# A change to a kernel

A Trainium2 kernel in Tile for eight cores. Each change is traced through the code before it is run; then its result is given, and at the end why.

## The inputs

From the reference program:

~~~python
kernel_name = 'mk_early_fusion_d1_tok_img1024_r4_171921'
~~~

The reference program's inputs, by name, type and shape, before any split over the cores:

~~~text
x: bfloat16 [16, 3, 112, 112]
txt: bfloat16 [16, 77, 256]
L0_tok_W: bfloat16 [256, 768]
L0_tok_b: bfloat16 [256]
L0_attn_W_attn: bfloat16 [3072, 256]
L0_attn_b_attn: bfloat16 [3072]
L0_attn_W_proj: bfloat16 [256, 1024]
L0_attn_b_proj: bfloat16 [256]
L0_ffn_in_proj_w: bfloat16 [4, 768, 256]
L0_ffn_in_proj_b: bfloat16 [4, 768]
L0_ffn_out_proj_w: bfloat16 [4, 256, 256]
L0_ffn_out_proj_b: bfloat16 [4, 256]
L0_ffn_ln1_w: bfloat16 [4, 256]
L0_ffn_ln1_b: bfloat16 [4, 256]
L0_ffn_lin1_w: bfloat16 [4, 1024, 256]
L0_ffn_lin1_b: bfloat16 [4, 1024]
L0_ffn_lin2_w: bfloat16 [4, 256, 1024]
L0_ffn_lin2_b: bfloat16 [4, 256]
L0_ffn_ln2_w: bfloat16 [4, 256]
L0_ffn_ln2_b: bfloat16 [4, 256]
L0_ffn_gate_w: bfloat16 [4, 256]
L0_ffn_gate_b: bfloat16 [4]
~~~

## The kernel

This version passes the check below. Parts that the changes do not touch are left out, as marked.

~~~python
from concourse import mybir
import concourse.bass as bass
from concourse.replica_groups import PhysicalAddress, get_dma_mask_from_physical, logical_to_physical_core_id
BF = mybir.dt.bfloat16
F32 = mybir.dt.float32
U32 = mybir.dt.uint32
ACT = mybir.ActivationFunctionType
OP = mybir.AluOpType
ET = mybir.EngineType
T = 126
EPS = 1e-5
GROUP = [list(range(8))]
PAIRS = ("core_a", "core_b")
ALL8 = PAIRS + ("hbm",)
def input_shard_spec():
    return {
        "x": (ALL8, None, None, None),
        "txt": (ALL8, None, None),
        "L0_attn_W_proj": (None, ALL8),
        "L0_ffn_in_proj_w": (PAIRS, "hbm", None),
        "L0_ffn_out_proj_w": (PAIRS, None, "hbm"),
        "L0_ffn_lin1_w": (PAIRS, "hbm", None),
        "L0_ffn_lin2_w": (PAIRS, None, "hbm"),
    }
PHASE = 8.52
PRIO = {
    "late": 4.44, "warm": 3040, "idle": 5547, "image": 1.52, "text": 1.74, "wtA": 3.37, "wtC": 1.17, "wtB": 4.89,
    "wa0": -4.37, "wa1": 11.62, "wa2": -4.92, "wa3": -2.17, "tables": -6.38, "sa": 4.65, "si": 11.59, "sl1": 6.65,
    "sl2": 3.6, "mask0": 2.71, "mask1": 0.77, "qk0": 2.57, "qk1": 7.49, "qk2": 7.98, "qk3": 0.51, "qk4": 5.75,
    "qk5": 8.25, "qk6": 7.45, "qk7": 3.11, "v00": 9.52, "v01": 9.81, "v10": 11.0, "v11": 16.28, "guard": 16.2,
    "s00": 4.85, "s01": 3.65, "s10": 8.03, "s11": 11.62, "e0a": 7.78, "e0b": 7.15, "e0c": 7.05, "e0d": 11.61,
    "e1a": 10.81, "e1b": 10.9, "e1c": 2.42, "e1d": 11.19, "e2a": 11.49, "e2b": 10.61, "e2c": 10.78, "e2d": 12.64,
    "e3a": 11.05, "e3b": 11.19, "e3c": 11.19, "e3d": 15.14, "attn0": 8.08, "proj0": 12.57, "x2T0": 6.04, "gate0": 7.86,
    "gw0": 7.34, "h20": -4.52, "acc0": 3.02, "attn1": 13.6, "proj1": 4.39, "x2T1": 1.71, "gate1": 1.82, "gw1": 6.64,
    "h21": 6.38, "acc1": 7.36, "hi": 6.32,
}
def idle(t, cols=0, fixed=True):
    c = Cost(t)
    c.cols = cols
    c.fixed = fixed
    return c
class Event:
    def __init__(self, t=None):
        self.t = t
def O(**c):
    return ("op", list(c.items()), False)
def N(**c):
    return ("op", list(c.items()), True)
class Cost(float):
    cols = None
    fixed = False
def pe(cols, n=1, dyn=0):
    c = Cost(max(cols / 1950.0, n * 0.03, dyn * 0.107))
    c.cols = cols
    return c
class Proc:
    def __init__(self, gen, prio, t):
        self.gen, self.prio, self.ready, self.pend, self.eng, self.req = gen, prio, t, t, None, None
class Sched:
    def __init__(self, banks, filler):
        self.t = {e: 0.0 for e in "PAVG"}
        self.t["P"] = 0.8
        self.filler = filler
        self.recent = []
        self.ticks = {}
        self.lead = 0
        self.warm = False
        self.free = [(0.0, i) for i in range(banks)]
        self.granted, self.held = [], {}
        self.procs = []
    def add(self, gen, prio=0, t=0.0):
        p = Proc(gen, prio, t)
        self.procs.append(p)
        self.step(p, None)
    def step(self, p, val):
        while True:
            try:
                r = p.gen.send(val)
            except StopIteration:
                self.procs.remove(p)
                return
            val = None
            if r[0] == "free":
                self.free += [(max(p.ready, p.pend), x if isinstance(x, int) else self.held.pop(id(x))) for x in r[1:]]
                self.free.sort()
            elif r[0] == "prio":
                p.prio = r[1]
            elif r[0] == "delay":
                p.ready += r[1]
            elif r[0] == "join":
                p.ready = max(p.ready, p.pend)
            elif r[0] == "set":
                r[1].t = max(p.ready, p.pend)
            elif r[0] == "add":
                self.add(r[1], p.prio if len(r) < 3 else r[2], max(p.ready, p.pend))
            else:
                p.req = r
                return
    def start(self, p):
        r = p.req
        if r[0] == "wait":
            return None if r[1].t is None else (max(p.ready, r[1].t), 0, None)
        if r[0] == "bank":
            return None if len(self.free) < r[1] else (max(p.ready, self.free[r[1] - 1][0]), 0, None)
        best = None
        for e, c in r[1]:
            lat = 0.0 if p.eng is None else 0.25 if p.eng == "P" and e != "P" else 0.02 if p.eng == e == "P" else 0.14
            s = max(self.t[e], p.ready + lat)
            if best is None or s + c < best[0] + best[1]:
                best = (s, c, e)
        return best
    def tick(self, t):
        return int((t + PHASE) / 3.413)
    def hot(self, t):
        return self.ticks.get(self.tick(t) - 1, 0) >= 3060
    def count(self, t, cols):
        k = self.tick(t)
        self.ticks[k] = self.ticks.get(k, 0) + cols
    def fill(self):
        t = self.t["P"]
        self.filler()
        self.recent.append((t, 512))
        self.count(t, 512)
        self.t["P"] = t + (0.27 if self.hot(t) else 0.43)
    def run(self):
        for _ in range(self.lead):
            self.fill()
        while self.procs:
            cand = [(self.start(p), p) for p in self.procs]
            cand = [(s, p) for s, p in cand if s is not None]
            assert cand, "nothing can run"
            lo = min(s[0] for s, _ in cand)
            s, p = min((x for x in cand if x[0][0] <= lo + 0.06), key=lambda x: (x[1].prio, x[0][0]))
            if s[1]:
                s, p = min((x for x in cand if x[0][1] and x[0][2] == s[2] and x[0][0] < s[0] + 0.5 * s[1]
                            and (x[1] is p or x[1].prio < p.prio - 0.3)), key=lambda x: (x[1].prio, x[0][0]))
            r = p.req
            if r[0] == "wait":
                p.ready = s[0]
                self.step(p, None)
            elif r[0] == "bank":
                p.ready = max(p.ready, self.free[r[1] - 1][0])
                self.granted = [x[1] for x in self.free[:r[1]]]
                del self.free[:r[1]]
                self.step(p, None)
            else:
                if s[2] == "P":
                    while s[0] - self.t["P"] > 0.3:
                        self.recent = [x for x in self.recent if x[0] > self.t["P"] - 3.4]
                        if sum(x[1] for x in self.recent) < PRIO["idle"]:
                            self.fill()
                        else:
                            self.t["P"] += 0.1
                    self.recent = [x for x in self.recent if x[0] > self.t["P"] - 3.4]
                    if self.warm and sum(x[1] for x in self.recent) < PRIO["warm"]:
                        self.fill()
                        s = (max(s[0], self.t["P"]), s[1], s[2])
                    c = getattr(s[1], "cols", None)
                    cols = s[1] * 1200 if c is None else c
                    self.recent.append((s[0], cols))
                    self.count(s[0], cols)
                    if not self.hot(s[0]) and isinstance(s[1], Cost) and not s[1].fixed:
                        s = (s[0], s[1] * 1.62, s[2])
                end = s[0] + s[1]
                self.t[s[2]] = end
                p.eng = s[2]
                if r[2]:
                    p.pend = max(p.pend, end)
                else:
                    p.ready = end
                self.step(p, s[2])
class K:
    def __init__(self, tc, ins, outs):
        self.tc, self.nc, self.ins, self.out = tc, tc.nc, ins, outs[0]
    def loads(self):
        nc, sb, ins = self.nc, self.sb, self.ins
        sp, ac = nc.sync.dma_start, nc.scalar.dma_start
        self.xA = xA = sb.tile([42, 16, 112], BF, name="xA")
        sp(out=xA[:], in_=ins["x"].rearrange("b c (g p) w -> (b c g) p w", p=16))
        self.wtok = wtok = sb.tile([128, 2, 768], BF, name="wtok")
        ac(out=wtok[:], in_=ins["L0_tok_W"].rearrange("(c p) k -> p c k", p=128))
        self.raw = raw = sb.tile([128, 16, 256], BF, name="raw")
        wv = ins["L0_attn_W_attn"].rearrange("(s m p) d -> p s m d", s=3, p=128)
        rv = raw[:].rearrange("p (s m) d -> p s m d", s=2)
        rows = self.rows1
        sp(out=self.tokb[0:1], in_=ins["L0_tok_b"].rearrange("(a d) -> a d", a=1))
        self.txt = txt = sb.tile([77, 2, 256], BF, name="txt")
        sp(out=txt[:], in_=ins["txt"].rearrange("b t d -> t b d"))
        sp(out=rv[:, 0, 0:2, :], in_=wv[:, 0, 0:2, :])
        ac(out=rv[:, 1, 0:2, :], in_=wv[:, 1, 0:2, :])
        sp(out=self.bt[0:16], in_=ins["L0_attn_b_attn"].rearrange("(m p) -> m p", p=128)[0:16])
        sp(out=rv[:, 0, 2:8, :], in_=wv[:, 0, 2:8, :])
        ac(out=rv[:, 1, 2:8, :], in_=wv[:, 1, 2:8, :])
        sa = sb.tile([128, 4, 128], BF, name="sh_a")
        sp(out=sa[:, 2:4, :], in_=ins["L0_attn_W_proj"].rearrange("(o p) d -> p o d", p=128))
        pid = nc.sync.partition_id()
        sp(out=sa[:, 0:2, :].rearrange("p k d -> p (k d)"), in_=ins["L0_attn_W_attn"][bass.ds(pid * 128 + 2048, 128), :])
        sp(out=rows[0:1, 512:1536], in_=ins["L0_attn_b_attn"].rearrange("(a d) -> a d", a=1)[:, 2048:3072])
        si = sb.tile([128, 8, 128], BF, name="sh_i")
        sp(out=si[:, 0:6, :].rearrange("p (o k) d -> p o (k d)", k=2),
           in_=ins["L0_ffn_in_proj_w"].rearrange("e (o p) d -> p (e o) d", p=128))
        sp(out=si[:, 6:8, :], in_=ins["L0_ffn_out_proj_w"].rearrange("e (o p) d -> p (e o) d", p=128))
        s1 = sb.tile([128, 8, 128], BF, name="sh_1")
        sp(out=s1[:].rearrange("p (o k) d -> p o (k d)", k=2),
           in_=ins["L0_ffn_lin1_w"].rearrange("e (o p) d -> p (e o) d", p=128))
        s2 = sb.tile([128, 8, 128], BF, name="sh_2")
        sp(out=s2[:].rearrange("p (o k) d -> p o (k d)", k=4),
           in_=ins["L0_ffn_lin2_w"].rearrange("e (o p) d -> p (e o) d", p=128))
        self.sh = [sa, si, s1, s2]
        sp(out=rows[0:1, 256:512], in_=ins["L0_attn_b_proj"].rearrange("(a d) -> a d", a=1))
        self.gw = gw = sb.tile([4, 256], BF, name="gw")
        sp(out=gw[:], in_=ins["L0_ffn_gate_w"][:, :])
        self.gb = gb = sb.tile([1, 4], BF, name="gb")
        sp(out=gb[:], in_=ins["L0_ffn_gate_b"].rearrange("(a e) -> a e", a=1))
    def late(self):
        nc, ins = self.nc, self.ins
        sp = nc.sync.dma_start
# ... lines 218 to 230 left out
    def consts(self):
        nc, sb = self.nc, self.sb
        g, v = nc.gpsimd, nc.vector
        def tile(shape, dt, name):
            t = sb.tile(shape, dt, name=name)
            setattr(self, name, t)
            return t
        def sel(t, pattern, op, fill, base, cm):
            g.affine_select(out=t, in_=t, pattern=pattern, compare_op=op, fill=fill, base=base, channel_multiplier=cm)
# ... lines 240 to 290 left out
        tmp = sb.tile([128, 4, 2], F32, name="partmp")
# ... lines 292 to 300 left out
        self.res = [sb.tile([128, 256], BF, name=f"res{b}") for b in range(2)]
# ... lines 302 to 313 left out
        tile([128, 4, 1024], BF, "wa")
        tile([128, 8, 512], BF, "wa2")
        tile([128, 8], F32, "gT")
        tile([1, 4], F32, "gbf")
    def mm(self, shape=(128, 512), dt=F32):
        bank = self.S.granted.pop(0)
        t = self.ps.tile(list(shape), dt, name="mm", tag=f"mm{bank}")
        self.S.held[id(t)] = bank
        self.keepalive.append(t)
        return t
    def cp(self, e, out, in_):
        if e == "A":
            self.nc.scalar.copy(out=out, in_=in_)
        elif e == "V":
            self.nc.vector.tensor_copy(out=out, in_=in_)
        else:
            self.nc.gpsimd.tensor_copy(out=out, in_=in_)
    def mul(self, *a, **k):
        self.nc.tensor.matmul(*a, **k)
    def tr(self, out, in_):
        n = in_.partition_size()
        self.nc.tensor.transpose(out, in_, self.idb[0:n, 0:n])
    def sel(self, r, n):
        return self.idb[:, r:r + n].unsqueeze(2).to_broadcast([128, n, T])
    def wblock(self, blocks, out, ev):
        n = len(blocks)
        yield ("bank", 1)
        pt = self.mm((128, 1024), BF)
        for i in range(0, n, 4):
            yield O(P=pe(128, 1) * min(4, n - i))
            for j in range(i, min(n, i + 4)):
                self.tr(pt[:, j * 128:j * 128 + 128], blocks[j])
        e = yield O(V=0.6 * n / 8, A=0.9 * n / 8)
        self.cp(e, out, pt[:, 0:n * 128])
        yield ("free", pt)
        yield ("set", ev)
    def share(self, idx, order, name):
# ... lines 351 to 353 left out
        every = self.wa2 if name == "a" else self.sb.tile([128, 8, n], BF, name=f"w_{name}")
# ... lines 355 to 366 left out
    def image(self):
        nc, sb = self.nc, self.sb
        yield ("wait", self.dma["x"])
        xB = sb.tile([42, 2, 7, 128], BF, name="xB")
        for h, e, lo, hi in ((0, "A", 0, 5), (1, "V", 0, 7), (0, "V", 5, 7)):
            yield N(**{e: (0.12 if e == "A" else 0.077) * (hi - lo) + 0.03})
            self.cp(e, xB[:, h, lo:hi].rearrange("j w (p i) -> j w p i", i=16),
                    self.xA[:, h * 8:h * 8 + 8, lo * 16:hi * 16].rearrange("j p (w i) -> j w p i", i=16))
        yield ("join",)
        yield ("add", self.late(), PRIO["late"])
        yield ("bank", 2)
        px = [self.mm((128, 7, 42), BF) for _ in range(2)]
# ... lines 379 to 397 left out
        xn = sb.tile([98, 256], BF, name="xni")
        yield from self.norm(ph[:], xn[:])
        self.hi = sb.tile([98, 256], BF, name="hi")
        def keep():
            yield O(A=0.28)
            nc.scalar.copy(out=self.hi[:], in_=ph[:])
            yield ("free", ph)
        yield ("add", keep(), PRIO["hi"])
        yield ("bank", 1)
        pt = self.mm((128, 2, 98), BF)
# ... lines 408 to 414 left out
    def text(self):
        nc, sb, w = self.nc, self.sb, self.work
        yield ("wait", self.dma["txt"])
        mv = w.tile([77, 2, 2], F32, name="mvt", bufs=1)
        for b in range(2):
            st = w.tile([T, 6], F32, name="st")
# ... lines 421 to 424 left out
        rs = w.tile([77, 2], F32, name="rst", bufs=1)
# ... lines 426 to 429 left out
        xn = sb.tile([77, 2, 256], BF, name="xnt")
# ... lines 431 to 444 left out
    def stats(self, src, cost=0.34):
        nc, w = self.nc, self.work
        n = src.partition_size()
        st = w.tile([T, 6], F32, name="st")
        yield O(V=cost)
        nc.vector.bn_stats(out=st[0:n], in_=src)
        mv = w.tile([T, 2], F32, name="mv")
        yield O(V=0.08)
        nc.vector.bn_aggr(out=mv[0:n], in_=st[0:n])
        rs = w.tile([T, 1], F32, name="rs")
# ... lines 455 to 459 left out
    def norm(self, src, dst):
        mv, rs = yield from self.stats(src)
        yield O(V=0.45)
        self.nc.vector.tensor_scalar(out=dst, in0=src, scalar1=mv[:, 0:1], scalar2=rs, op0=OP.subtract, op1=OP.mult)
    def tables(self):
        nc = self.nc
        yield ("wait", self.dma["g"])
# ... lines 467 to 496 left out
    def values(self, b, half):
# ... lines 498 to 504 left out
        for k in range(2):
            self.mul(pv[:], lhsT=self.hT[:, k, b, :], rhs=self.wa2[:, half * 4:half * 4 + 4, k * 128:k * 128 + 128],
                     start=False, stop=(k == 1))
        e = yield O(V=0.6, A=0.48)
# ... lines 509 to 511 left out
    def mask(self, b):
        nc, sb, w = self.nc, self.sb, self.work
        yield ("wait", self.ev["qk0"])
        yield ("bank", 1)
        pb = self.mm((T, 2, T))
        yield O(P=0.2)
        self.mul(pb[:, 0, :], lhsT=self.qk_[0:64, 0, 0, b, :], rhs=self.qk_[0:64, 0, 1, b, :], start=True, stop=True)
        s0 = w.tile([T, T], F32, name="s0", bufs=2)
# ... lines 520 to 524 left out
        wk = w.tile([T, T], F32, name="wk", bufs=2)
        yield O(V=0.2)
        nc.vector.scalar_tensor_tensor(out=wk[:], in0=ff, scalar=-1.0, in1=self.neg[:], op0=OP.mult, op1=OP.add)
        ec = w.tile([T, T], F32, name="ec", bufs=2)
        yield N(A=0.3)
        nc.scalar.activation(out=ec[:], in_=ff, func=ACT.Exp, scale=-1.0)
        nff = sb.tile([T, T], F32, name=f"nff{b}")
# ... lines 532 to 535 left out
        m8 = w.tile([T, 8], F32, name="m8", bufs=2)
# ... lines 537 to 541 left out
        keep = sb.tile([T, T], F32, name=f"keep{b}")
        yield O(V=0.2)
        nc.vector.scalar_tensor_tensor(out=keep[:], in0=wk[:], scalar=-2e38, in1=self.dg[:], op0=OP.is_lt, op1=OP.max)
        m = w.tile([T, T], BF, name="m", bufs=2)
# ... lines 546 to 552 left out
        mT = self.mT[b] = sb.tile([T, T], BF, name=f"mT{b}")
# ... lines 554 to 557 left out
    def scores(self, b, g):
# ... lines 559 to 570 left out
        s = [self.mm((T, 4, T)) for _ in range(2)]
        yield O(P=idle(0.55, 504, False))
        for c in range(4):
            for r in range(2):
# ... lines 575 to 590 left out
    def safe_p(self, out, qk, scale, bias):
# ... lines 592 to 599 left out
        t = w.tile([T, 4, T], F32, name="sf_t", bufs=1)
        mx = w.tile([T, 4], F32, name="sf_m", bufs=1)
# ... lines 602 to 610 left out
        p = w.tile([T, 4, T], BF, name="sf_p", bufs=1)
# ... lines 612 to 619 left out
    def attn(self, b):
        nc, w = self.nc, self.work
        pT = self.pT[b]
        yn = w.tile([T, 16, 64], BF, name="yn", tag="f")
# ... lines 624 to 626 left out
        def scale(h0, n, py):
            rz = self.rz[:, b * 16 + h0:b * 16 + h0 + n]
            yield O(V=0.09)
            nc.vector.reciprocal(out=rz, in_=py[:, :, 64])
            yield O(V=0.34)
            nc.vector.tensor_tensor(out=yn[:, h0:h0 + n, :], in0=py[:, :, 0:64],
                                    in1=rz.unsqueeze(2).to_broadcast([T, n, 64]), op=OP.mult)
            yield ("free", py)
            yield ("set", done[h0 // 4])
# ... lines 636 to 649 left out
        yT = w.tile([128, 8, T], BF, name="yT", tag="f")
# ... lines 651 to 655 left out
        self.mul(po[:], lhsT=self.shift[:], rhs=self.txt[:, b, :], start=False, stop=False)
        self.mul(po[:], lhsT=self.shI[:, b, :], rhs=self.hi[:], start=False, stop=False)
        yield O(P=pe(1024))
        for c in range(8):
# ... lines 660 to 665 left out
        for c in range(8):
            if c % 4 == 0:
                yield O(P=pe(4 * 256))
            self.mul(po[:], lhsT=yT[:, c, :], rhs=self.wa2[:, c, 256:512], start=False, stop=(c == 7))
        yield ("set", self.ev[f"po{b}"])
        h2 = self.h2[:, b, :]
        kept = Event()
        def keep():
            yield O(A=0.28)
            nc.scalar.copy(out=h2, in_=po[:])
            yield ("set", kept)
            yield ("set", self.ev[f"h2{b}"])
        yield ("add", keep(), PRIO[f"h2{b}"])
        st = w.tile([T, 6], F32, name="st")
        yield O(V=0.34)
        nc.vector.bn_stats(out=st[:], in_=po[:])
        mv = w.tile([T, 2], F32, name="mv")
        yield O(V=0.08)
        nc.vector.bn_aggr(out=mv[:], in_=st[:])
        nm = w.tile([T, 1], F32, name="nm", bufs=2)
        yield N(V=0.08)
        nc.vector.tensor_scalar(out=nm[:], in0=mv[:, 0:1], scalar1=-1.0, scalar2=None, op0=OP.mult)
        rs = w.tile([T, 1], F32, name="rs")
# ... lines 689 to 694 left out
        xb = w.tile([T, 256], BF, name="xb", bufs=2)
# ... lines 696 to 708 left out
    def gate(self, b, nm, rs, kept):
# ... lines 710 to 712 left out
        ps = self.mm((128, 16))
        yield O(P=idle(0.6))
        for k in range(2):
            self.mul(ps[:, k:k + 1], lhsT=self.h2[:, b, k * 128:k * 128 + 128], rhs=rs[:], start=True, stop=False)
            self.mul(ps[:, k:k + 1], lhsT=nm[:].to_broadcast([T, 128]), rhs=rs[:], start=False, stop=True)
        xm = w.tile([128, 2], F32, name="xm", bufs=2)
        yield O(V=0.08)
        nc.vector.tensor_scalar(out=xm[:], in0=ps[:, 0:2], scalar1=1.0 / T, scalar2=None, op0=OP.mult)
        yield O(P=idle(0.4))
        for k in range(2):
            self.mul(ps[0:1, 4:8], lhsT=xm[:, k:k + 1], rhs=self.gT[:, k * 4:k * 4 + 4], start=(k == 0), stop=(k == 1))
        lg = w.tile([1, 8], F32, name="lg", bufs=2)
        nc.gpsimd.memset(lg[:, 4:8], -1e30)
        yield O(V=0.08)
        nc.vector.tensor_tensor(out=lg[:, 0:4], in0=ps[0:1, 4:8], in1=self.gbf[:], op=OP.add)
        mx = w.tile([1, 8], F32, name="mx", bufs=2)
        ix = self.ix[b]
        yield O(V=0.16)
        nc.vector.max_with_indices(out_max=mx[:], out_indices=ix[:], in_=lg[:])
        yield ("add", self.gatew(b, mx, ps), PRIO[f"gw{b}"])
        self.S.warm = not self.safe
        yield O(P=idle(1.9))
        self.exp_of[b] = [nc.values_load(ix[0:1, s:s + 1], engines=[ET.PE], min_val=0, max_val=3,
                                         skip_runtime_bounds_check_because="index of the largest of four") for s in range(2)]
        yield ("set", self.ev[f"e{b}"])
        offs = [nc.values_load(ix[0:1, s:s + 1], engines=[ET.SP], min_val=0, max_val=3,
                               skip_runtime_bounds_check_because="index of the largest of four") * 2048 for s in range(2)]
        for s in range(2):
            for i, src in enumerate((self.wl1, self.wl2)):
                nc.sync.dma_start(out=self.own[b * 2 + s][:, i * 2048:i * 2048 + 2048], in_=src[:, bass.ds(offs[s], 2048)])
            yield ("set", self.ev[f"w{b * 2 + s}"])
    def gatew(self, b, mx, ps):
        nc, sb, w = self.nc, self.sb, self.work
        ng = w.tile([1, 1], F32, name="ng", bufs=2)
        yield O(V=0.08)
        nc.vector.tensor_scalar(out=ng[:], in0=mx[:, 0:1], scalar1=-1.0, scalar2=None, op0=OP.mult)
        ge = w.tile([1, 4], F32, name="ge", bufs=2)
        gs = w.tile([1, 1], F32, name="gs", bufs=2)
        yield O(A=0.3)
        nc.scalar.activation(out=ge[:], in_=mx[:, 0:4], func=ACT.Exp, bias=ng[:], accum_out=gs[:])
        yield O(V=0.08)
        nc.vector.reciprocal(out=gs[:], in_=gs[:])
        yield O(V=0.14)
        nc.vector.tensor_scalar(out=ge[:, 0:2], in0=ge[:, 0:2], scalar1=gs[:], scalar2=None, op0=OP.mult)
        yield O(P=idle(0.45))
        self.mul(ps[:, 8:10], lhsT=self.onesf[:], rhs=ge[:, 0:2], start=True, stop=True)
        gv = self.gv[b]
        yield O(V=0.08)
        nc.vector.tensor_copy(out=gv[:], in_=ps[:, 8:10])
        yield ("free", ps)
        gl = w.tile([128, 2, T], BF, name="gl", bufs=2)
        for s in range(2):
            yield O(V=0.2)
            nc.vector.tensor_scalar(out=gl[:, s, :], in0=self.esel[:, 3, :], scalar1=gv[:, s:s + 1], scalar2=None, op0=OP.mult)
        yield ("wait", self.ev[f"e{b}"])
        yield ("prio", PRIO[f"acc{b}"])
        yield ("bank", 1)
        pa = self.mm((T, 256))
        yield O(P=0.45)
        for s in range(2):
            self.mul(pa[:], lhsT=gl[:, s, :], rhs=self.erows[:, bass.ds(self.exp_of[b][s] * 256, 256)], start=(s == 0), stop=(s == 1))
        yield ("wait", self.ev[f"h2{b}"])
        yield O(V=0.38)
        nc.vector.tensor_tensor(out=self.acc[:, b, :], in0=pa[:], in1=self.h2[:, b, :], op=OP.add)
        yield ("free", pa)
        yield ("set", self.ev[f"acc{b}"])
    def expert(self, b, slot):
        nc, sb, w = self.nc, self.sb, self.work
        yield ("wait", self.ev[f"x2T{b}"])
        yield ("wait", self.ev[f"e{b}"])
        rank = b * 2 + slot
        e = self.exp_of[b][slot]
        base = e * 2048
        xT = self.x2T[:, b]
        tab = self.etab[:].rearrange("p e f -> p (e f)")[:, bass.ds(e * 128, 128)]
        row = self.erows[:, bass.ds(e * 256, 256)]
        yield ("bank", 2)
        pq = self.mm((128, 512))
        pk = self.mm((128, 512))
        pqv = pq[:, 0:2 * T].rearrange("p (c t) -> p c t", c=2)
        pkv = pk[:, 0:2 * T].rearrange("p (c t) -> p c t", c=2)
        def proj(dst, m):
            for k in range(2):
                o = m // 3 * 1024 + k * 384 + m % 3 * 128
                self.mul(dst, lhsT=self.wi[:, bass.ds(base + o, 128)], rhs=xT[:, k, :], start=(m >= 2 and k == 0), stop=(k == 1),
                         skip_group_check=True)
        yield O(P=pe(504, 4, 4))
        for m in (2, 3):
            proj(pkv[:, m - 2, :], m)
        yield O(P=pe(756, 5, 5))
        self.mul(pqv, lhsT=tab, rhs=self.sel(0, 2), start=True, stop=True)
        for m in (0, 1):
            proj(pqv[:, m, :], m)
        self.mul(pq[:, 256:268], lhsT=tab, rhs=self.idb[:, 8:20], start=True, stop=True)
        qm = w.tile([128, 2, 2, T], BF, name="qm")
        kT = w.tile([128, 2, T], BF, name="kf")
        nw = self.nw[b * 2 + slot] = w.tile([128, 12], F32, name="nw")
        yield ("add", self.keys(b, slot, kT, pk, pkv, row, base))
        eng = yield O(A=0.72, V=0.78)
        for p in range(2):
            if eng == "A":
                nc.scalar.activation(out=qm[:, p], in_=pqv, func=ACT.Identity, scale=self.par[:, p:p + 1])
            else:
                nc.vector.tensor_scalar(out=qm[:, p], in0=pqv, scalar1=self.par[:, p:p + 1], scalar2=None, op0=OP.mult)
        yield ("wait", self.ev[f"k{b * 2 + slot}"])
        def cols():
            yield O(**{eng: 0.1})
            self.cp(eng, nw[:], pq[:, 256:268])
            yield ("free", pq)
        yield ("add", cols())
        yield ("prio", PRIO[f"e{rank}b"])
        pT = w.tile([T, 4, 4, T], BF, name="pT")
        for half in range(2):
            if self.safe:
                for r in (half * 2, half * 2 + 1):
                    rr = slice(r * 32, r * 32 + 32)
                    yield from self.safe_p(pT[:, r], [(qm[rr, i % 2, i // 2, :], kT[rr, i // 2, :]) for i in range(4)], 0.25, None)
                yield ("set", self.ev[f"f{b * 2 + slot}{half}"])
                continue
            yield ("bank", 2)
            s = [self.mm((T, 4, T)) for _ in range(2)]
            yield O(P=idle(0.36, 252, False))
            for c in range(2):
                for r in range(2):
                    rr = slice((half * 2 + r) * 32, (half * 2 + r) * 32 + 32)
                    self.mul(s[r][:, c * 2:c * 2 + 2, :], lhsT=kT[rr, c, :], rhs=qm[rr, :, c, :], start=True, stop=True)
            yield ("add", self.exps(pT, half, s, b * 2 + slot))
        for half in range(2):
            yield ("wait", self.ev[f"f{b * 2 + slot}{half}"])
        yield ("wait", self.ev[f"fv{b * 2 + slot}"])
        yield ("prio", PRIO[f"e{rank}c"])
        v = self.vF[:, b * 2 + slot]
        yield ("bank", 1)
        po = self.mm((T, 16, 17))
        yield O(P=idle(1.0, 272, False))
        for r in range(4):
            for c in range(2):
                for p in range(2):
                    h = c * 8 + r * 2 + p
                    self.mul(po[:, h, :], lhsT=pT[:, r, c * 2 + p, :], rhs=v[:, h, :], start=True, stop=True)
        i0 = 32 + (b * 2 + slot) * 16
        rz = self.rz[:, i0:i0 + 16]
        yield O(V=0.1)
        nc.vector.reciprocal(out=rz, in_=po[:, :, 16])
        yield ("set", self.ev[f"z{b * 2 + slot}"])
        on = w.tile([T, 16, 16], BF, name="on")
        yield O(V=0.36)
        nc.vector.tensor_tensor(out=on[:], in0=po[:, :, 0:16], in1=rz.unsqueeze(2).to_broadcast([T, 16, 16]), op=OP.mult)
        yield ("free", po)
        yield ("bank", 1)
        pt = self.mm((128, 2, T), BF)
        onf = on[:].rearrange("q h d -> q (h d)")
        yield O(P=0.25)
        for k in range(2):
            self.tr(pt[:, k, :], onf[:, k * 128:k * 128 + 128])
        oT = w.tile([128, 2, T], BF, name="oT")
        eng = yield O(A=0.27, V=0.25)
        self.cp(eng, oT[:], pt[:])
        yield ("free", pt)
        yield ("bank", 1)
        pr = self.mm((T, 256))
        yield O(P=pe(1024, 5, 3))
        self.mul(pr[:], lhsT=self.esel[:, 0, :], rhs=row, start=True, stop=False)
        for k in range(2):
            self.mul(pr[:, k * 128:k * 128 + 128], lhsT=xT[:, k, :], rhs=self.idb[:], start=False, stop=False)
        for k in range(2):
            self.mul(pr[:], lhsT=oT[:, k, :], rhs=self.wi[:, bass.ds(base + k * 1024 + 768, 256)], start=False, stop=(k == 1))
        yield ("set", self.ev[f"o{b * 2 + slot}"])
        n1 = w.tile([T, 256], BF, name="n1")
        yield from self.norm(pr[:], n1[:])
        yield ("free", pr)
        yield ("bank", 1)
        pt = self.mm((128, 512), BF)
        p1 = pt[:, 0:2 * T].rearrange("p (k t) -> p k t", k=2)
        yield O(P=0.25)
        for k in range(2):
            self.tr(p1[:, k, :], n1[:, k * 128:k * 128 + 128])
        x1 = w.tile([128, 2, T], BF, name="x1")
        nw = self.nw[b * 2 + slot]
        eng = yield O(V=0.52, A=0.69)
        for k in range(2):
            if eng == "A":
                nc.scalar.activation(out=x1[:, k, :], in_=p1[:, k, :], func=ACT.Identity, scale=nw[:, 8 + k:9 + k],
                                     bias=nw[:, 10 + k:11 + k])
            else:
                nc.vector.tensor_scalar(out=x1[:, k, :], in0=p1[:, k, :], scalar1=nw[:, 8 + k:9 + k], scalar2=nw[:, 10 + k:11 + k],
                                        op0=OP.mult, op1=OP.add)
        yield ("free", pt)
        yield ("prio", PRIO[f"e{rank}d"])
        lw = w.tile([T, 256], F32, name="lw", bufs=3)
        yield ("add", self.lnw(lw, row, b, slot))
        f = w.tile([128, 8, T], BF, name="f")
        own = self.own[b * 2 + slot]
        yield ("wait", self.ev[f"w{b * 2 + slot}"])
        for half in range(2):
            yield ("bank", 1)
            pf = self.mm((128, 4, T))
            for j in range(4):
                yield O(P=pe(2 * T, 2))
                for k in range(2):
                    o = half * 1024 + k * 512 + j * 128
                    self.mul(pf[:, j, :], lhsT=own[:, o:o + 128], rhs=x1[:, k, :], start=(k == 0), stop=(k == 1))
            yield ("add", self.relu(f, half, pf, b * 2 + slot))
        yield ("bank", 1)
        p2 = self.mm((T, 256))
        yield O(P=pe(512, 3, 1))
        self.mul(p2[:], lhsT=self.esel[:, 1, :], rhs=row, start=True, stop=False)
        for k in range(2):
            self.mul(p2[:, k * 128:k * 128 + 128], lhsT=x1[:, k, :], rhs=self.idb[:], start=False, stop=False)
        for half in range(2):
            yield ("wait", self.ev[f"r{b * 2 + slot}{half}"])
            yield O(P=pe(1024, 4))
            for c in range(half * 4, half * 4 + 4):
                self.mul(p2[:], lhsT=f[:, c, :], rhs=own[:, 2048 + c * 256:2304 + c * 256], start=False, stop=(c == 7))
        st = w.tile([T, 6], F32, name="st")
        yield O(V=0.34)
        nc.vector.bn_stats(out=st[:], in_=p2[:])
        mv = w.tile([T, 2], F32, name="mv")
        yield O(V=0.08)
        nc.vector.bn_aggr(out=mv[:], in_=st[:])
        rs = w.tile([T, 1], F32, name="rs")
        rt, tt = Event(), Event()
        def root():
            yield O(A=0.19)
            nc.scalar.activation(out=rs[:], in_=mv[:, 1:2], func=ACT.Ln, bias=self.eps[0:T, :])
            yield O(A=0.1)
            nc.scalar.activation(out=rs[:], in_=rs[:], func=ACT.Exp, scale=-0.5)
            yield ("set", rt)
        t = w.tile([T, 256], F32, name="t", bufs=3)
        def scale():
            yield ("wait", tt)
            yield ("wait", rt)
            yield ("wait", self.ev[f"a{b}" if slot else f"acc{b}"])
            dst = self.res[b][0:T, :] if slot else self.acc[:, b, :]
            yield O(V=0.4)
            nc.vector.scalar_tensor_tensor(out=dst, in0=t[:], scalar=rs[:], in1=self.acc[:, b, :], op0=OP.mult, op1=OP.add)
            yield ("set", self.ev[f"out{b}" if slot else f"a{b}"])
        yield ("add", root())
        yield ("add", scale())
        yield O(V=0.42)
        nc.vector.scalar_tensor_tensor(out=t[:], in0=p2[:], scalar=mv[:, 0:1], in1=lw[:], op0=OP.subtract, op1=OP.mult)
        yield ("free", p2)
        yield ("set", tt)
    def lnw(self, lw, row, b, slot):
        yield ("bank", 1)
        pl = self.mm((T, 256))
        yield O(P=pe(256, 1, 1))
        self.mul(pl[:], lhsT=self.esel[:, 4, :], rhs=row, start=True, stop=True)
        gate = self.gv[b][0:T, slot:slot + 1]
        eng = yield O(A=0.4, V=0.35)
        if eng == "A":
            self.nc.scalar.activation(out=lw[:], in_=pl[:], func=ACT.Identity, scale=gate)
        else:
            self.nc.vector.tensor_scalar(out=lw[:], in0=pl[:], scalar1=gate, scalar2=None, op0=OP.mult)
        yield ("free", pl)
    def exps(self, pT, half, s, i):
        for r in range(2):
            yield O(A=0.48)
            self.nc.scalar.activation(out=pT[:, half * 2 + r], in_=s[r][:], func=ACT.Exp, scale=0.25)
            yield ("free", s[r])
        yield ("set", self.ev[f"f{i}{half}"])
    def relu(self, f, half, pf, i):
        nc = self.nc
        nw = self.nw[i]
        eng = yield O(A=1.0, V=1.03)
        for j in range(4):
            c = half * 4 + j
            if eng == "A":
                nc.scalar.activation(out=f[:, c, :], in_=pf[:, j, :], func=ACT.Relu, bias=nw[:, c:c + 1])
            else:
                nc.vector.tensor_scalar(out=f[:, c, :], in0=pf[:, j, :], scalar1=nw[:, c:c + 1], scalar2=0.0, op0=OP.add, op1=OP.max)
        yield ("free", pf)
        yield ("set", self.ev[f"r{i}{half}"])
    def keys(self, b, slot, kT, pk, pkv, row, base):
        xT = self.x2T[:, b]
        i = b * 2 + slot
        pv = pk[0:T, 256:512]
        eng = yield O(A=0.27, V=0.33)
        self.cp(eng, kT[:], pkv)
        yield ("set", self.ev[f"k{i}"])
        yield O(P=pe(768, 3, 3))
        self.mul(pv, lhsT=self.esel[:, 2, :], rhs=row, start=True, stop=False)
        for k in range(2):
            self.mul(pv, lhsT=xT[:, k, :], rhs=self.wi[:, bass.ds(base + 1024 + k * 384 + 128, 256)], start=False, stop=(k == 1))
        v = self.vF[:, i]
        eng = yield O(V=0.35, A=0.28)
        self.cp(eng, v[:, :, 0:16], pv.rearrange("k (h d) -> k h d", d=16))
        yield ("free", pk)
        yield ("set", self.ev[f"fv{i}"])
    def body(self):
        sb = self.sb
        self.dma = {k: Event(t) for k, t in dict(x=2.63, wt=4.2, txt=4.1, w0=5.1, w1=7.3, sa=7.9, si=9.0, sl1=10.0, sl2=10.8, g=13.0).items()}
        names = ["hT", "tT", "wtA", "wtB", "wtC", "wv"] + [f"wa{i}" for i in range(4)] + [f"qk{i}" for i in range(8)]
        names += [f"{a}{b}" for a in ("v0", "v1", "m", "p0", "p1", "x2T", "e", "acc", "a", "po", "y", "h2", "out") for b in range(2)]
        names += [f"{a}{i}" for a in ("fv", "w", "z", "o", "k") for i in range(4)]
        names += [f"{a}{i}{h}" for a in "fr" for i in range(4) for h in range(2)]
        self.ev = {n: Event() for n in names}
        self.nff, self.mT, self.exp_of, self.nw = {}, {}, {}, {}
        self.ix = [self.sb.tile([1, 8], U32, name=f"ix{b}") for b in range(2)]
        self.gv = [self.sb.tile([128, 2], F32, name=f"gv{b}") for b in range(2)]
        self.safe = False
        self.pT = [self.work.tile([T, 2, 2, 4, T], BF, name="pT") for _ in range(2)]
        dummy = self.pw.tile([128, 512], F32, name="warm")
        def filler():
            self.mul(dummy[:], lhsT=self.wz[:, 0:128], rhs=self.wz[:], start=True, stop=True)
        flat = [self.raw[:].rearrange("p m d -> p (m d)"), self.wa[:].rearrange("p g d -> p (g d)"),
                self.sb.tile([128, 4096], BF, name="own2")[:], self.sb.tile([128, 4096], BF, name="own3")[:]]
        self.own = [flat[0], flat[1], flat[2], flat[3]]
        self.keepalive = []
        S = self.S = Sched(7, filler)
        S.lead = 7
        def after(d, gen):
            yield ("wait", self.dma[d])
            yield from gen
        S.add(self.image(), PRIO["image"])
        S.add(self.text(), PRIO["text"])
        wt = [self.wtok[:, i % 2, i // 2 * 128:i // 2 * 128 + 128] for i in range(12)]
        wT = self.wT[:].rearrange("p a b -> p (a b)")
        for i, n in enumerate(("wtA", "wtB", "wtC")):
            S.add(after("wt", self.wblock(wt[i * 4:i * 4 + 4], wT[:, i * 512:i * 512 + 512], self.ev[n])), PRIO[n])
        for g in range(4):
            blk = [self.raw[:, i * 8 + c, k * 128:k * 128 + 128] for c in (2 * g, 2 * g + 1) for i in range(2) for k in range(2)]
            S.add(after("w0" if g == 0 else "w1", self.wblock(blk, self.wa[:, g, :], self.ev[f"wa{g}"])), PRIO[f"wa{g}"])
        S.add(self.tables(), PRIO["tables"])
        for i, (order, name) in enumerate(([[0, 1, 2, 3], "a"], ([0, 2, 4, 1, 3, 5, 6, 7], "i"),
                                           ([0, 2, 4, 6, 1, 3, 5, 7], "l1"), ([0, 4, 1, 5, 2, 6, 3, 7], "l2"))):
            S.add(self.share(i, order, name), PRIO["s" + name])
        S.add(self.qk(0), PRIO["qk0"])
        for b in range(2):
            S.add(self.mask(b), PRIO[f"mask{b}"])
        for c in range(1, 8):
            S.add(self.qk(c), PRIO[f"qk{c}"])
        for b in range(2):
            for half in range(2):
                S.add(self.values(b, half), PRIO[f"v{b}{half}"])
        S.add(self.guard(), PRIO["guard"])
        self.layers(S)
        self.est = dict(S.t)
        print("EST", self.est, sorted((round(e.t, 1), n) for n, e in self.ev.items()))
    def layers(self, S):
        for b in range(2):
            for g in range(2):
                S.add(self.scores(b, g), PRIO[f"s{b}{g}"])
            S.add(self.attn(b), PRIO[f"attn{b}"])
        for i in range(4):
            if self.safe:
                S.run()
            S.add(self.expert(i // 2, i % 2), PRIO[f"e{i}a"])
        S.run()
    def guard(self):
        nc, sb = self.nc, self.sb
        ok = sb.tile([T, 104], F32, name="ok")
        def inside(src, c0, n, lo, hi):
            if lo is not None:
                yield O(V=0.13)
                nc.vector.tensor_scalar(out=ok[:, c0:c0 + n], in0=src, scalar1=lo, scalar2=None, op0=OP.is_ge)
                yield O(V=0.13)
                nc.vector.scalar_tensor_tensor(out=ok[:, c0:c0 + n], in0=src, scalar=hi, in1=ok[:, c0:c0 + n], op0=OP.is_le,
                                               op1=OP.mult)
            else:
                yield O(V=0.13)
                nc.vector.tensor_scalar(out=ok[:, c0:c0 + n], in0=src, scalar1=hi, scalar2=None, op0=OP.is_le)
        for i in range(4):
            yield ("wait", self.ev[f"z{i}"])
        yield from inside(self.rz[:, 0:32], 0, 32, 1e-16, 1e13)
        yield from inside(self.es[:], 96, 8, None, 1e13)
        yield from inside(self.rz[:, 32:96], 32, 64, 1e-30, 1e26)
        for i in range(4):
            yield ("wait", self.ev[f"o{i}"])
        yield ("bank", 1)
        pk = self.mm((128, 104))
        yield O(P=0.25)
        self.mul(pk[:], lhsT=self.onesT[:], rhs=ok[:], start=True, stop=True)
        mine = sb.tile([128, 1], F32, name="cnt")
        yield O(V=0.2)
        nc.vector.reduce_sum(out=mine[:], in_=pk[:], axis=mybir.AxisListType.X)
        yield ("free", pk)
        every = sb.tile([128, 8, 1], F32, name="cnts")
        with self.tc.collective(replica_groups=GROUP, shared_outs=[every[:]], sems=1, stream="guard") as cc:
            (recv,) = cc.sems
            cc.remote_dma_broadcast_einops(every[:], mine[:], remote_sem=recv, repeat="R p f -> S p R f")
            cc.wait_inc(recv, 16, acquire=[every[:]])
        self.cnts = every
    def fallback(self):
        nc = self.nc
        self.safe = True
        for e in self.ev.values():
            e.t = 0.0
        for n in [f"{a}{b}" for a in ("p0", "p1", "x2T", "e", "acc", "a", "po", "y", "h2", "out") for b in range(2)] + \
                [f"{a}{i}" for a in ("fv", "w", "z", "o", "k") for i in range(4)] + \
                [f"{a}{i}{h}" for a in "fr" for i in range(4) for h in range(2)]:
            self.ev[n].t = None
        for b in range(2):
            nff, keep = self.nff[b]
            nc.vector.tensor_tensor(out=keep[:], in0=keep[:], in1=self.cz[:], op=OP.mult)
            nc.vector.tensor_tensor(out=nff[:], in0=nff[:], in1=keep[:], op=OP.mult)
            nc.vector.tensor_scalar(out=keep[:], in0=keep[:], scalar1=-1.0, scalar2=1e30, op0=OP.add, op1=OP.mult)
            nc.vector.tensor_tensor(out=nff[:], in0=nff[:], in1=keep[:], op=OP.add)
        self.pT = [self.work.tile([T, 2, 2, 4, T], BF, name="pT") for _ in range(2)]
        self.S = Sched(7, lambda: None)
        self.layers(self.S)
    def run(self):
        nc, tc = self.nc, self.tc
        with tc.sbuf_pool(name="sb", bufs=1) as sb, tc.sbuf_pool(name="work", bufs=4) as work, \
                tc.psum_pool(name="ps", bufs=1) as ps, tc.psum_pool(name="pw", bufs=1) as pw:
            self.sb, self.work, self.ps, self.pw = sb, work, ps, pw
            with tc.manual_schedule(engines={ET.PE, ET.DVE, ET.Activation}):
                self.consts()
                self.loads()
                self.body()
                cnt = self.sb.tile([1, 1], F32, name="least")
                nc.vector.tensor_reduce(out=cnt[:], in_=self.cnts[0:1].rearrange("p r f -> p (r f)"), axis=mybir.AxisListType.X,
                                        op=OP.min)
                self.cnti = self.sb.tile([1, 1], U32, name="cnti")
# ... lines 1127 to 1145 left out
        slots, stores, held = [[], []], [[], []], [[], []]
# ... lines 1147 to 1170 left out
def kernel(tc, ins, outs):
    K(tc, ins, outs).run()
~~~

## The check

Each version is built for the chip and then run in the instruction-level simulator with its race detector on. The run must end, and the outputs must be finite and agree with the reference within bounds. A version can fail by a data race, a semaphore race, a deadlock, NaN or inf, wrong values, a read of memory that it has not written, or a refusal by the build. The simulator fills memory that was never written with NaN and refuses most reads of bytes that still belong to an earlier tile. Tile gives a tile its slot at its first write; tiles of one tag take their slots in the order in which the code first writes them, while other ready work may be reordered; a deadlock over slots is found when the kernel is built.

## Change 1, to the kernel above

~~~diff
--- before.py
+++ after.py
@@ -24,15 +24,15 @@
     }
 PHASE = 8.52
 PRIO = {
-    "late": 4.44, "warm": 3040, "idle": 5547, "image": 1.52, "text": 1.74, "wtA": 3.37, "wtC": 1.17, "wtB": 4.89,
-    "wa0": -4.37, "wa1": 11.62, "wa2": -4.92, "wa3": -2.17, "tables": -6.38, "sa": 4.65, "si": 11.59, "sl1": 6.65,
-    "sl2": 3.6, "mask0": 2.71, "mask1": 0.77, "qk0": 2.57, "qk1": 7.49, "qk2": 7.98, "qk3": 0.51, "qk4": 5.75,
-    "qk5": 8.25, "qk6": 7.45, "qk7": 3.11, "v00": 9.52, "v01": 9.81, "v10": 11.0, "v11": 16.28, "guard": 16.2,
-    "s00": 4.85, "s01": 3.65, "s10": 8.03, "s11": 11.62, "e0a": 7.78, "e0b": 7.15, "e0c": 7.05, "e0d": 11.61,
-    "e1a": 10.81, "e1b": 10.9, "e1c": 2.42, "e1d": 11.19, "e2a": 11.49, "e2b": 10.61, "e2c": 10.78, "e2d": 12.64,
-    "e3a": 11.05, "e3b": 11.19, "e3c": 11.19, "e3d": 15.14, "attn0": 8.08, "proj0": 12.57, "x2T0": 6.04, "gate0": 7.86,
-    "gw0": 7.34, "h20": -4.52, "acc0": 3.02, "attn1": 13.6, "proj1": 4.39, "x2T1": 1.71, "gate1": 1.82, "gw1": 6.64,
-    "h21": 6.38, "acc1": 7.36, "hi": 6.32,
+    "late": 7.66, "warm": 2855, "idle": 3981, "image": 0.95, "text": 7.01, "wtA": 10.55, "wtC": 5.3, "wtB": 2.96,
+    "wa0": 5.61, "wa1": 9.2, "wa2": -3.43, "wa3": -2.19, "tables": -5.93, "sa": 14.55, "si": 5.99, "sl1": 9.48,
+    "sl2": 2.67, "mask0": -3.44, "mask1": -6.16, "qk0": -9.92, "qk1": 5.65, "qk2": 7.66, "qk3": -5.14, "qk4": 7.67,
+    "qk5": 9.43, "qk6": 7.75, "qk7": -3.76, "v00": 12.79, "v01": 9.38, "v10": 14.85, "v11": 12.84, "guard": 12.46,
+    "s00": 4.38, "s01": -2.1, "s10": 9.74, "s11": 12.93, "e0a": 7.06, "e0b": 1.47, "e0c": 9.36, "e0d": 12.03,
+    "e1a": 10.31, "e1b": 25.71, "e1c": 4.81, "e1d": 9.49, "e2a": 15.79, "e2b": 9.89, "e2c": 0.37, "e2d": 4.93,
+    "e3a": 8.76, "e3b": 8.99, "e3c": 11.89, "e3d": 12.11, "attn0": 6.04, "proj0": 14.84, "x2T0": 3.43, "gate0": 10.55,
+    "gw0": 6.56, "h20": 4.93, "acc0": 5.35, "attn1": 16.11, "proj1": 1.46, "x2T1": 5.6, "gate1": 3.3, "gw1": 3.88,
+    "h21": 5.25, "acc1": -0.33, "hi": 6.71,
 }
 def idle(t, cols=0, fixed=True):
     c = Cost(t)
@@ -899,7 +899,7 @@
                                         op0=OP.mult, op1=OP.add)
         yield ("free", pt)
         yield ("prio", PRIO[f"e{rank}d"])
-        lw = w.tile([T, 256], F32, name="lw", bufs=3)
+        lw = w.tile([T, 256], F32, name="lw")
         yield ("add", self.lnw(lw, row, b, slot))
         f = w.tile([128, 8, T], BF, name="f")
         own = self.own[b * 2 + slot]
@@ -938,7 +938,7 @@
             yield O(A=0.1)
             nc.scalar.activation(out=rs[:], in_=rs[:], func=ACT.Exp, scale=-0.5)
             yield ("set", rt)
-        t = w.tile([T, 256], F32, name="t", bufs=3)
+        t = w.tile([T, 256], F32, name="t")
         def scale():
             yield ("wait", tt)
             yield ("wait", rt)
~~~

### Trace

1. Hunk one replaces every value in `PRIO`. The values order the emission of the PE, DVE and ACT work that `Sched` emits, and they hold the two filler thresholds `warm` (3040 to 2855) and `idle` (5547 to 3981). No shape, index, tag or semaphore is named there. Hunk two removes `bufs=3` from `lw`, tag `lw`, [126, 256] F32. Hunk three does the same for `t`, tag `t`, same shape. Both now take the default of the pool, `work` with `bufs=4`.

2. Names in `PRIO`. The new dictionary lists `late`, `warm`, `idle`, `image`, `text`, `wtA/B/C`, `wa0..3`, `tables`, `sa`, `si`, `sl1`, `sl2`, `mask0/1`, `qk0..7`, `v00..v11`, `guard`, `s00..s11`, `e0a..e3d`, and the per-batch names up to `acc1` and `hi`. It is the same key set, so each printed lookup, such as `PRIO[f"e{rank}d"]`, resolves.

3. Size. One `lw` slot is 256 * 4 = 1024 bytes per partition, and one `t` slot is the same, so growth is 2048 bytes. The full total cannot be formed, because consts, share, tables and run are partly left out. The printed large tiles (three gathered weights of 16384, own2 and own3 at 8192 each, raw, wa and wa2 at 8192 each, four `pT` slots of 4032, and others) reach roughly 185 to 190 KB against the 208 KiB that the Trainium skill gives as usable. The unseen remainder leaves a small risk of no space.

4. Slots of `lw` and `t`. Does any trip wait on them? Experts are ranks 0, 1, 2, 3, each making one `lw` and one `t` in the main pass. Four tiles meet four slots, so the fourth no longer waits for a release. This strictly removes a wait.

5. Tag `pT`: two attention tiles plus four expert tiles for four slots. Each is 16 * 126 * 2 = 4032 bytes. Could a fifth first write come before a release in emission order? Expert (b, slot) starts with `yield ("wait", self.ev[f"x2T{b}"])`, which comes after attention b. Ranks 0 and 1 therefore follow the reads of `pT[0]`, and at most `pT[1]` lives beside them. Ranks 2 and 3 follow the end of attention 1, so at most the four expert tiles live together. That bound comes from events and holds for any priority.

6. Tag `f`: `yn` and `yT` from each attention, and one `f` per expert, over four slots. Before `x2T0` no expert tile exists, so two attentions need at most four. Between `x2T0` and `x2T1` the live set is f0, f1, yn1, yT1, again four. Afterwards it is f0 to f3. Even the new `attn1` at 16.11, which puts attention 1 after much of experts 0 and 1, stays within this.

7. Tags `mv` and `rs`. An attention's `rs` is still read in `gate`, by `rhs=rs[:]`. Experts of that batch wait for `e{b}`, set later in the same process. Each expert holds one `rs` at a time, the `norm` one and then the final one. With attention 1 alive, only experts 0 and 1 can be running: three tiles. With all four experts, no attention tile lives: four. The final `rs` may stay until `scale()`, which waits `acc{b}` or `a{b}`. `mv` follows the same bound.

8. PSUM banks in `Sched(7, filler)`. Can the new order make the `assert cand` fire? Attention's `po` stays while it works. Expert `pq` and `pk` are freed by `cols` and `keys`, which ask for none. `p2` waits only for `relu`, which already holds its `pf` and frees it. `ps` of the gate is freed in `gatew` before that asks for `pa`. On the printed lines no ring of holders appears. The left-out parts of share, image and attn cannot be counted.

9. Reads with no event behind them. `stt` into `t` reads `in1=lw[:]`, while `lw` is written by the spawned `lnw`. Is the write emitted first? Nothing waits for it. `lnw` inherits `e{rank}d`, the priority the expert then runs at, and becomes ready no later than the expert. The expert still has to take banks for two `pf` and one `p2`, run the eight hidden blocks, the second-layer matmuls, `bn_stats` and `bn_aggr`. `lnw` would have to lose tie after tie at equal priority. That is remote, and the relative priorities of the two are equal for any number in the table.

10. The same pattern in `cols`: `nw` is copied from `pq[:, 256:268]` by a spawned process that inherits `e{rank}a`, and the expert reads `nw[:, 8 + k:9 + k]` later without a wait. Here the new numbers matter: rank 2 has `e2a` 15.79 against `e2b` 9.89 and `e2c` 0.37, so the copy can be passed over. The copy costs 0.1 on one engine, ready at the moment `k2` is set. Lower-numbered work that starts within 0.06 of it can be picked before it. The expert must meanwhile go through scores, four exponentials, values, reciprocal, transpose, projection and a norm, several microseconds with cross-engine latencies of 0.14 to 0.25 that leave gaps on A and V. Starvation across all of that is unlikely, though no printed event excludes it. Rank 1 is milder: `e1a` 10.31, and `e1b` 25.71 holds the expert back rather than the copy.

11. Overwritten buffers. `own[0]` is `raw` and `own[1]` is `wa`, refilled by the DMAs in `gate`. Are earlier readers emitted before them? Gate 0 follows attention 0, which follows both `scores` of batch 0 and hence the projections out of `wa`, themselves after the `wblock` reads of `raw`. The dependency tracking then orders the overwrite. Any other reader in left-out lines cannot be judged.

12. Filler. A lower `idle` means fewer filler matmuls into `dummy`; all carry `start=True, stop=True` on a tile in its own pool `pw`. Their count affects time only. The Trainium skill says matmuls start and complete in program order on TensorE, so repeated overwrites of one bank by that engine from one row tile are harmless.

13. Weighing. The slot change only loosens waits, and the reordering respects the events that carry data. The riskiest access is the `nw` read of step 10, whose closing line is the long event-gated path from `yield ("add", cols())` to `x1`. The next risk is 2 KiB of space. Neither leads to a failure on printed lines, so the forecast is that the version passes.

Verdict before the run: it passes the check (chance of passing: 77 in 100).

### Result

The version passed the check.

## Why change 1 passed

A near version deadlocked:

~~~text
concourse.bass_interp.DeadlockException: Deadlock detected!
Tile lw_1313 (needed by I-1346, InstTensorScalarPtr from kernel.py::966) is waiting for a slot of tag 'lw' (without tag= or offset=, a tile's tag is its name) of pool 'work' (bufs=3); all of that tag's slots are held by lw_1103, lw_1232, lw_1275.
Tile mm_1393 (needed by I-1398, InstMatmult from kernel.py::332) is waiting for a slot of tag 'mm2' of pool 'ps' (bufs=1); all of that tag's slots are held by mm_1328.
If the tiles on a line above must be live at the same time, raise bufs= for their tag or give some of them another tag.
[cut]
~~~

From that version to this one (the hunks that bear on the fault; one other is left out):

~~~diff
--- before.py
+++ after.py
@@ -25,13 +25,13 @@
 PHASE = 8.52
 PRIO = {
-    "late": 6.76, "warm": 2855, "idle": 4133, "image": 1.65, "text": 3.53, "wtA": 9.07, "wtC": 8.67, "wtB": 1.87,
-    "wa0": 3.6, "wa1": 7.51, "wa2": -2.87, "wa3": 0.56, "tables": -4.14, "sa": 10.79, "si": -0.03, "sl1": 7.16,
-    "sl2": 2.91, "mask0": -3.1, "mask1": -4.9, "qk0": -11.56, "qk1": 6.28, "qk2": 7.11, "qk3": -5.34, "qk4": 8.54,
-    "qk5": 9.43, "qk6": 4.19, "qk7": -3.82, "v00": 10.35, "v01": 8.79, "v10": 12.08, "v11": 11.53, "guard": 16.92,
-    "s00": 3.51, "s01": 3.11, "s10": 8.49, "s11": 11.36, "e0a": 7.06, "e0b": 2.39, "e0c": 9.5, "e0d": 12.03,
-    "e1a": 10.08, "e1b": 19.84, "e1c": 2.64, "e1d": 9.35, "e2a": 17.73, "e2b": 9.94, "e2c": -0.79, "e2d": 4.18,
-    "e3a": 7.46, "e3b": 7.82, "e3c": 11.89, "e3d": 12.11, "attn0": 5.59, "proj0": 11.44, "x2T0": 11.06, "gate0": 13.31,
-    "gw0": 5.68, "h20": 2.34, "acc0": 6.32, "attn1": 14.75, "proj1": -2.7, "x2T1": 4.76, "gate1": -9.06, "gw1": 1.69,
-    "h21": -0.39, "acc1": 3.14, "hi": 5.57,
+    "late": 7.66, "warm": 2855, "idle": 3981, "image": 0.95, "text": 7.01, "wtA": 10.55, "wtC": 5.3, "wtB": 2.96,
+    "wa0": 5.61, "wa1": 9.2, "wa2": -3.43, "wa3": -2.19, "tables": -5.93, "sa": 14.55, "si": 5.99, "sl1": 9.48,
+    "sl2": 2.67, "mask0": -3.44, "mask1": -6.16, "qk0": -9.92, "qk1": 5.65, "qk2": 7.66, "qk3": -5.14, "qk4": 7.67,
+    "qk5": 9.43, "qk6": 7.75, "qk7": -3.76, "v00": 12.79, "v01": 9.38, "v10": 14.85, "v11": 12.84, "guard": 12.46,
+    "s00": 4.38, "s01": -2.1, "s10": 9.74, "s11": 12.93, "e0a": 7.06, "e0b": 1.47, "e0c": 9.36, "e0d": 12.03,
+    "e1a": 10.31, "e1b": 25.71, "e1c": 4.81, "e1d": 9.49, "e2a": 15.79, "e2b": 9.89, "e2c": 0.37, "e2d": 4.93,
+    "e3a": 8.76, "e3b": 8.99, "e3c": 11.89, "e3d": 12.11, "attn0": 6.04, "proj0": 14.84, "x2T0": 3.43, "gate0": 10.55,
+    "gw0": 6.56, "h20": 4.93, "acc0": 5.35, "attn1": 16.11, "proj1": 1.46, "x2T1": 5.6, "gate1": 3.3, "gw1": 3.88,
+    "h21": 5.25, "acc1": -0.33, "hi": 6.71,
 }
 def idle(t, cols=0, fixed=True):
@@ -900,5 +900,5 @@
         yield ("free", pt)
         yield ("prio", PRIO[f"e{rank}d"])
-        lw = w.tile([T, 256], F32, name="lw", bufs=3)
+        lw = w.tile([T, 256], F32, name="lw")
         yield ("add", self.lnw(lw, row, b, slot))
         f = w.tile([128, 8, T], BF, name="f")
~~~

The place most likely to break was the fourth `lw`. Each expert calls `lw = w.tile([T, 256], F32, name="lw")` once. The slot is taken at the first write, in `lnw`, and is given back only after the expert's `op0=OP.subtract, op1=OP.mult` instruction has read `in1=lw[:]`. PE, DVE and ACT run in the order that `Sched` emits. `Sched` tracks engine times and PSUM banks, but not slots of `work`.

Without `bufs=3` the tag takes the pool's `bufs=4`: four experts, four slots, so the fourth write in the main pass waits for no reader, whatever `PRIO` is.

The near version had three slots. Its message shows `lw_1313`, needed by I-1346, waiting while `lw_1103`, `lw_1232` and `lw_1275` hold them all. I-1346 is an `InstTensorScalarPtr`, which fits `lnw`'s DVE branch. Likely the reader that would free a slot stood behind it on DVE. The `mm2` line is likely the consequence: `mm_1328` would be the `pl` that I-1346 reads.

The starting kernel also had `bufs=3`; its different `PRIO` gave an order in which a slot came free in time. The new `PRIO` with three slots, and the near `PRIO` with four, are not run. The rule comes from the code and the message.

On a chip. No chip run of this version is shown, and a pass in the simulator leaves that open.

The trace in hindsight. The forecast was right. Step 4 decided it: "Four tiles meet four slots", though it spoke only of a removed wait, not of the deadlock that three slots can cause under a new order.

Step 12 is false: "Their count affects time only". `fill` advances `self.t["P"]` and the `hot` count, from which `run` chooses the next work, so the filler count can change the emission order. Step 10's "ready at the moment `k2` is set" is not exact either: the expert spawns `cols` after its own `qm` work and after the wait on that event, so the copy is ready at the later of the two.

Steps 9 and 10 asked about `lw` and `nw` being read before they are written; the pass settles both for this order only. Step 3's "roughly 185 to 190 KB" was a guess; the build found space. Steps 6, 7, 8 and 11 rest partly on left-out lines of attn, image and qk.

To carry over. When a change reorders emission on in-order engines, count for each pool tag how many tiles can be live together, first written with their last reader not yet emitted, and compare that with `bufs`, since this scheduler models banks but not slots.
